# A change to a kernel

A Trainium2 kernel in raw Bass. Each change is traced through the code before it is run; then its result is given, and at the end why.

## The inputs

From the reference program:

~~~python
kernel_name = 'mk_gnn_resnorm_d2_gnn_r16_06e600'
~~~

The reference program's inputs, by name, type and shape:

~~~text
x: float32 [3125, 128]
src: int32 [100000]
dst: int32 [100000]
L0_gnn_W_self1: float32 [128, 128]
L0_gnn_W_neigh1: float32 [128, 128]
L0_gnn_b1: float32 [128]
L0_gnn_W_self2: float32 [128, 128]
L0_gnn_W_neigh2: float32 [128, 128]
L0_gnn_b2: float32 [128]
L1_gnn_W_pre0: float32 [256, 128]
L1_gnn_b_pre0: float32 [128]
L1_gnn_W_post0: float32 [1664, 128]
L1_gnn_b_post0: float32 [128]
L1_gnn_W_lin0: float32 [128, 128]
L1_gnn_b_lin0: float32 [128]
L1_gnn_ln_w0: float32 [128]
L1_gnn_ln_b0: float32 [128]
L1_gnn_W_pre1: float32 [256, 128]
L1_gnn_b_pre1: float32 [128]
L1_gnn_W_post1: float32 [1664, 128]
L1_gnn_b_post1: float32 [128]
L1_gnn_W_lin1: float32 [128, 128]
L1_gnn_b_lin1: float32 [128]
L1_gnn_ln_w1: float32 [128]
L1_gnn_ln_b1: float32 [128]
~~~

## The kernel

This version passes the check below. Parts that the changes do not touch are left out, as marked.

~~~python
import concourse.bass as bass
from concourse import mybir
from contextlib import ExitStack
F32 = mybir.dt.float32
I32 = mybir.dt.int32
BF16 = mybir.dt.bfloat16
F16 = mybir.dt.float16
ALU = mybir.AluOpType
ACT = mybir.ActivationFunctionType
AX = mybir.AxisListType
P = 128
F = 128
N = 3125
E = 100000
NT = -(-N // P)
LAST = N - (NT - 1) * P
WIN = 14
STEPS = 784
NIT = STEPS // (2 * WIN)
# ... lines 20 to 22 left out
NG = 5
GT = NT // NG
BIG = 3.0e38
OUT_OF_RANGE = 1.0e6
EPS = 1.0e-5
# ... lines 28 to 33 left out
MAX_COUNT = 250
REC_PAD = WINDOW
# ... lines 36 to 50 stand in the diff
               w_pre1, b_pre1, w_post1, b_post1, w_lin1, b_lin1, ln_w1, ln_b1, out):
    ctx = ExitStack()
    with ctx:
        def sb(name, shape, dt=F32):
            return ctx.enter_context(nc.sbuf_tensor(name, shape, dt))
# ... lines 56 to 62 stand in the diff
        spill = nc.dram_tensor("spill", [P, NT * 2 * F], F32).ap()
        X = sb("X", [P, NT, F])
        H = sb("H", [P, NT, F])
        C = sb("C", [P, NT, F])
        Y = sb("Y", [P, NT, F])
        MS = sb("MS", [P, 2, NT, F])
        MEAN, STD = MS[:, 0], MS[:, 1]
        big = sb("big", [P, NT * 3 * F])
        XS = big[:].bitcast(BF16).rearrange("p (a c f) -> p a c f", c=3, f=2 * F)
        EXT = big[:, 0:NT * 2 * F].rearrange("p (a f) -> p a f", f=2 * F)
        A = sb("A", [P, 2, NT, P], BF16)
        rows = sb("rows", [P, 2, WIN, F])
        rowsf = rows[:].rearrange("p w s f -> p (w s f)")
# ... lines 76 to 80 left out
        weights = sb("weights", [P, NW, F])
        vectors = sb("vectors", [P, NV, F])
        ident = sb("ident", [P, P])
        ones = sb("ones", [P, P])
        runm = sb("runm", [P, 3, P])
        cin = sb("cin", [P, 2, P + 1])
# ... lines 87 to 100 stand in the diff
        hot_c = histf[:, o:o + ONE * CODES // 2].bitcast(BF16).rearrange("p (t c) -> p t c", c=CODES)
# ... lines 102 to 141 left out
        recpad = yf[:, GT * NS:GT * NS + 2 * WT]
        chunks = big[:].bitcast(I32)[:, 0:NT * SAMPLE].rearrange("p (a b) -> p a b", b=SAMPLE)
# ... lines 144 to 154 stand in the diff
        dst_in = sem("dst_in")
# ... lines 156 to 174 left out
        table_ready = sem("table_ready")
        table_in = sem("table_in")
        table_done = sem("table_done")
# ... lines 178 to 186 left out
        sums_out = sem("sums_out")
        class ScanSems:
            def __init__(self, name):
                self.staged = sem(name + "staged")
# ... lines 191 to 197 left out
                self.carry_turned = sem(name + "carry_turned")
# ... lines 199 to 218 stand in the diff
        evac = sem("evac")
        out_ready = sem("out_ready")
        out_stored = sem("out_stored")
# ... lines 222 to 226 left out
        def _(sp):
# ... lines 228 to 246 left out
            sp.dma_start(X[0:LAST, NT - 1, :], x[(NT - 1) * P:N, :]).then_inc(x_in, 16)
# ... lines 248 to 252 left out
            with nc.allow_non_contiguous_dma(reason="one value for each slice"):
# ... lines 254 to 259 stand in the diff
                    sp.wait_ge(sems.stored[w], 16)
            sp.wait_ge(rec_out, 32)
            sp.wait_ge(starts_in, 16)
            with sp.Fori(0, NT) as b:
                sp.wait_ge(windows_read, b * 2 + 2)
                for j in range(PER_BLOCK):
                    e = sp.value_load(startrow[0:1, bass.ds(b * PER_BLOCK + j, 1)], min_val=0, max_val=E)
# ... lines 267 to 273 stand in the diff
                    for w in range(2):
                        sp.wait_ge(z.scan_ops, it * (4 * WIN) + (SCAN0 + 2 * WIN * (2 * NIT * g + w + 1)))
                        sp.dma_start(hist_v[:, bass.ds((it * 2 + w) * (WIN * 2 * F), WIN * 2 * F)],
                                     hist[:, w].rearrange("p s f -> p (s f)")).then_inc(z.stored[w], 16)
            def general_sums(g):
                with sp.If(flagged(sp)):
                    if g == 1:
                        sp.wait_ge(table_ready, 1)
                        sp.dma_start(tables[0].rearrange("(b p) f -> p b f", p=P), H[:]).then_inc(table_in, 16)
                    if g > 1:
                        sp.wait_ge(spill_ready, g - 1)
                        sp.dma_start(spill, EXT.rearrange("p a f -> p (a f)")).then_inc(spilled, 16)
                    store_history(general, g)
                    if g > 1:
                        sp.wait_ge(unspill_ready, g - 1)
                        sp.dma_start(EXT.rearrange("p a f -> p (a f)"), spill).then_inc(spilled, 16)
# ... lines 290 to 304 stand in the diff
                act.dma_start(weights[:, at, :], w).then_inc(weights_in, 16)
            for l, w in enumerate((w_pre0, w_pre1)):
                act.dma_start(weights[:, W_PRE[l]:W_PRE[l] + 2, :], w.rearrange("(a p) f -> p a f", p=P))\
                    .then_inc(weights_in, 16)
            for l, w in enumerate((w_post0, w_post1)):
                at = W_POST[l]
                act.dma_start(weights[:, at, :], w[0:F, :]).then_inc(weights_in, 16)
# ... lines 312 to 315 left out
            for i, v in enumerate((b1, b2, b_pre0, b_post0, b_lin0, ln_w0, ln_b0, b_pre1, b_post1, b_lin1,
                                   ln_w1, ln_b1)):
                act.dma_start(vectors[:, i, :], v.partition_broadcast(P)).then_inc(weights_in, 16)
# ... lines 319 to 324 stand in the diff
                act.wait_ge(a_stored[w], 16)
            asked = [0]
            def function(o, i, func):
                asked[0] += 1
                act.wait_ge(act_ask, asked[0])
                nc.scalar.activation(o, i, func).then_inc(act_did, 1)
            def take_sums(k, b, bank, width):
# ... lines 332 to 334 left out
                c.then_inc(sums_out, 1)
            def make_block(b, slot, first=False):
                act.wait_ge(summed, b + 1)
                act.wait_ge(a_stored[slot], (b - slot) * 8 + 16)
# ... lines 339 to 363 left out
            def dense(d):
                n = ITEMS[d]
                with act.Fori(0, NG) as g:
                    for q in range(n):
                        act.wait_ge(turned, g * n + (ITEM_BASE[d] + q))
                        act.wait_ge(product, g * n + (ITEM_BASE[d] + max(q - 1, 0)))
                        nc.scalar.copy(lhs[:, q % 2, :], turnf[:, 0:GT * P]).then_inc(copied, 1)
            def squares_of(z, g):
                with act.Fori(0, NIT) as it:
                    for w in range(2):
                        act.wait_ge(z.landed[w], it * (16 * WIN) + 16 * WIN * (NIT * g + 1))
                        act.wait_ge(z.scan_ops, it * (4 * WIN) + (SCAN0 + 2 * WIN * (2 * NIT * g + w - 1)))
# ... lines 376 to 389 stand in the diff
            make_block(0, 0, first=True)
            with act.Fori(0, NT // 2) as i:
# ... lines 392 to 400 left out
            dense("sage1")
            function(M2, M1, ACT.Sqrt)
# ... lines 403 to 413 stand in the diff
            nc.gpsimd.memset(shift, 0.0).then_inc(pool_chain, 1)
# ... lines 415 to 441 left out
            def gather(z, g, table):
# ... lines 443 to 452 left out
                for w in range(2):
                    pool.wait_ge(z.stored[w], 16 * (1 + NIT * (g + 1)))
# ... lines 455 to 464 left out
                for b in range(NT):
# ... lines 466 to 472 stand in the diff
                        pool.wait_ge(table_in, 16)
                    gather(general, g, (x, tables[0], tables[1], tables[2])[g])
# ... lines 475 to 481 stand in the diff
        def _(pe):
# ... lines 483 to 488 stand in the diff
            pe.wait_ge(pe_go, 2)
            nc.tensor.matmul(acc[:, 3, 0:P], tiny[:, 4:5].to_broadcast([P, P]), ident[:],
# ... lines 491 to 498 left out
            def add_block(k, b, bank, slot, width, a0, a1):
                if a0 == 0:
                    pe.wait_ge(sums_out, b + (NT * k + 1))
# ... lines 502 to 538 left out
            def carries(z, g):
                pe.wait_ge(z.scan_ops, SCAN0 + 4 * WIN * NIT * (g + 1))
# ... lines 541 to 543 left out
                pe.wait_ge(z.carry, g + 1)
# ... lines 545 to 561 stand in the diff
                        m.then_inc(turned, 1)
                        pe.wait_ge(copied, g * n + (ITEM_BASE[d] + q + 1))
                        if q == 0:
                            pe.wait_ge(evac, g * EVAC[d] + EVAC_BASE[d])
                        c0, c1, first, final = at[q]
                        for t in range(GT):
                            m = nc.tensor.matmul(acc[:, t, c0:c1], lhs[:, q % 2, t * P:(t + 1) * P],
                                                 weights[:, rhs[q]:rhs[q] + (c1 - c0) // F, :]
                                                 .rearrange("p a f -> p (a f)"), start=first, stop=final)
                        m.then_inc(product, 1)
            flat = lambda t: t[:].rearrange("p a f -> p (a f)")
# ... lines 573 to 576 left out
            general_sums(1)
# ... lines 578 to 592 stand in the diff
            chain = [0]
            link_sem = [dve_chain]
            def link(ins):
                chain[0] += 1
                ins.then_inc(link_sem[0], 1)
                dve.wait_ge(link_sem[0], chain[0])
            asks = [0]
            def ask():
                asks[0] += 1
                dve.sem_inc(act_ask, 1)
                dve.wait_ge(act_did, asks[0])
            def over_f(t):
                return t.unsqueeze(2).to_broadcast([P, NT, F])
            def over_n(i, n=NT):
                return vectors[:, i, :].unsqueeze(1).to_broadcast([P, n, F])
# ... lines 608 to 610 left out
            dve.sem_inc(padded, 1)
            dve.sem_inc(main.scan_ops, SCAN0)
# ... lines 613 to 618 stand in the diff
            dve.sem_inc(zeroed, 1)
            link(v.memset(fix[:, 0, :], 0.0))
# ... lines 621 to 631 left out
            dve.sem_inc(pe_go, 1)
# ... lines 633 to 680 left out
            dve.sem_inc(pe_go, 1)
# ... lines 682 to 694 left out
            for g in range(NG):
                link(v.tensor_tensor(jc, chunks[:, g * GT:(g + 1) * GT, :],
                                     NODE[:, g * GT:(g + 1) * GT].unsqueeze(2).to_broadcast([P, GT, SAMPLE]),
# ... lines 698 to 705 stand in the diff
            def parts(t, at, rest):
                link(v.tensor_copy(XS[:, :, 0, at:at + F], t))
# ... lines 708 to 714 left out
            link(v.tensor_reduce(tiny[:, 1:2], M0, AX.X, ALU.max))
# ... lines 716 to 721 stand in the diff
            link(v.tensor_scalar(DEGC, DEGC, 1.0, None, ALU.add))
# ... lines 723 to 726 left out
            dve.sem_inc(pe_go, 1)
# ... lines 728 to 731 left out
            dve.sem_inc(flag_ready, 1)
            dve.sem_inc(parts_ready, 1)
# ... lines 734 to 752 left out
            link(v.reciprocal(ATT, LOGD))
# ... lines 754 to 759 stand in the diff
                    link(v.tensor_copy(stage[:, w, :], idx[:, w * WIN:(w + 1) * WIN]))
                dve.sem_inc(z.staged, 2)
                dve.sem_inc(z.start, 1)
# ... lines 763 to 769 stand in the diff
                            dve.wait_ge(z.squared, it * 2 + (2 * NIT * g + w + 1))
                        dve.wait_ge(z.stored[w], it * 16 + 16 * (1 + NIT * g))
                        for s in range(WIN):
                            done = it * (4 * WIN) + (SCAN0 + 4 * WIN * NIT * g + 2 * WIN * w + 2 * s - 1)
                            last = hist[:, w, s - 1, :] if s else hist[:, 1 - w, WIN - 1, :]
                            k = (it * 2 + w) * WIN + s
                            second = squares if kind == SUM else rows
# ... lines 777 to 780 left out
                            v.scalar_tensor_tensor(hist[:, w, s, F:2 * F], last[:, F:2 * F],
                                                   col[:, bass.ds(k, 1)], second[:, w, s, :], o0b, o2)\
# ... lines 783 to 788 stand in the diff
                    link(v.tensor_tensor_scan(cin[:, h, 1:P + 1], runm[:, m, :], turn[:, h, 0:P], 0.0,
                                              o0, op))
                dve.sem_inc(z.carry, 1)
                dve.wait_ge(z.carry_turned, g + 1)
                dve.wait_ge(z.first_in, 16 * (g + 1))
                for h, op in ((0, o1), (1, o2)):
# ... lines 795 to 829 stand in the diff
                return t[:].rearrange("p a f -> p (a f)")[:, bass.ds(g * (GT * F), GT * F)]\
                    .rearrange("p (a f) -> p a f", f=F)
            def add_bias(d, dest, bias):
                evacuate(d, lambda g: v.tensor_tensor(tiles(dest, g), acc[:, :, 0:F], over_n(bias, GT), ALU.add)
                         .then_inc(evac, 1))
            def layernorm(t):
                link(v.tensor_reduce(M0, t[:], AX.X, ALU.add))
                link(v.tensor_scalar(M0, M0, 1.0 / F, None, ALU.mult))
                link(v.tensor_tensor(t[:], t[:], over_f(M0), ALU.subtract))
                sq = EXT[:, :, 0:F]
                link(v.tensor_tensor(sq, t[:], t[:], ALU.mult))
                link(v.tensor_reduce(M1, sq, AX.X, ALU.add))
                link(v.tensor_scalar(M1, M1, 1.0 / F, EPS, ALU.mult, ALU.add))
# ... lines 843 to 849 stand in the diff
            dve.sem_inc(table_ready, 1)
# ... lines 851 to 927 stand in the diff
        'L1_gnn_b_post1', 'L1_gnn_W_lin1', 'L1_gnn_b_lin1', 'L1_gnn_ln_w1', 'L1_gnn_ln_b1']
# ... lines 929 to 941 left out
~~~

## The check

Each version is built for the chip and then run in the instruction-level simulator with its race detector on. The run must end, and the outputs must be finite and agree with the reference within bounds. A version can fail by a data race, a semaphore race, a deadlock, NaN or inf, wrong values, a read of memory that it has not written, or a refusal by the build. The simulator fills memory that was never written with NaN and refuses most reads of bytes that still belong to an earlier tile.

## Change 1, to the kernel above

~~~diff
--- before.py
+++ after.py
@@ -36,15 +36,19 @@
 FLAG_FROM = 0.5
 assert NT * PER_BLOCK * CODES < 2 ** 24
 SUM, EXTREME = 0, 1
-DENSE = ["sage0", "sage1", "pre0", "post0", "pre1", "post1"]
-ITEMS = {"sage0": 2, "sage1": 2, "pre0": 1, "post0": 6, "pre1": 1, "post1": 6}
+DENSE = ["sage0", "sage1", "pre0", "pre1"]
+ITEMS = {"sage0": 2, "sage1": 2, "pre0": 1, "pre1": 1}
 ITEM_BASE = {d: 1 + NG * sum(ITEMS[c] for c in DENSE[:i]) for i, d in enumerate(DENSE)}
-EVAC = {"sage0": 1, "sage1": 1, "pre0": 2, "post0": 2, "pre1": 2, "post1": 2}
+EVAC = {"sage0": 1, "sage1": 1, "pre0": 2, "pre1": 2}
 EVAC_BASE = {d: 1 + NG * sum(EVAC[c] for c in DENSE[:i]) for i, d in enumerate(DENSE)}
 W_SAGE, W_PRE, W_LIN, W_POST = [0, 2], [4, 6], [8, 9], [10, 23]
 NW = 36
 V_B, V_BPRE, V_BPOST, V_BLIN, V_LNW, V_LNB = [0, 1], [2, 7], [3, 8], [4, 9], [5, 10], [6, 11]
 NV = 12
+SLOT = [0, 1, 2, 1, 2]
+LAG = 2
+PRE = GT
+assert GT == 5 and NT % 2 == 1 and NT // 2 + 1 <= NIT - NIT // 2
 SCAN0 = 4 * WIN
 def gnn_kernel(nc, x, src, dst, w_self1, w_neigh1, b1, w_self2, w_neigh2, b2,
                w_pre0, b_pre0, w_post0, b_post0, w_lin0, b_lin0, ln_w0, ln_b0,
@@ -56,7 +60,7 @@
         def sem(name):
             return ctx.enter_context(nc.semaphore(name))
         tables = [nc.dram_tensor(f"table{i}", [NT * P, F], F32).ap() for i in range(3)]
-        history = nc.dram_tensor("history", [P * STEPS, 2 * F], F32).ap()
+        history = nc.dram_tensor("history", [P * STEPS + 1, 2 * F], F32).ap()
         records = nc.dram_tensor("records", [(P * STEPS + REC_PAD) * 2], F32).ap()
         starts = nc.dram_tensor("starts", [2 * P], I32).ap()
         counts = nc.dram_tensor("counts", [NT, P, NT * P], BF16).ap()
@@ -87,14 +91,21 @@
         fix = sb("fix", [P, 2, 2 * F])
         small = sb("small", [P, 16, NT])
         tiny = sb("tiny", [P, 32])
+        stats = sb("stats", [P, 2, GT, 2])
         icol = sb("icol", [P, 3, NT], I32)
         fixI = sb("fixI", [P, 1], I32)
         flagI = sb("flagI", [1, 1], I32)
         lhs = rowsf[:, 0:2 * GT * P].rearrange("p (a b) -> p a b", a=2)
-        scratch = rowsf[:, 0:NT * F].rearrange("p (a b) -> p a b", b=F)
+        lhs_ext = rowsf[:, 0:3 * 2 * P].rearrange("p (a b) -> p a b", a=3)
+        lhs_u = rowsf[:, 6 * P:9 * P].rearrange("p (a b) -> p a b", a=3)
+        staged = rowsf[:, 9 * P:9 * P + 2 * GT * F].rearrange("p (s t f) -> p s t f", s=2, f=F)
+        bn = rowsf[:, 9 * P + 2 * GT * F:9 * P + 2 * GT * F + 6]
         squares = MS[:].rearrange("p m a f -> p (m a f)")[:, 0:2 * WIN * F]\
             .rearrange("p (w s f) -> p w s f", w=2, s=WIN)
         keep = A[:].rearrange("p s a d -> p (s a d)").bitcast(F32)[:, 0:STEPS]
+        af = A[:].rearrange("p s a d -> p (s a d)").bitcast(F32)
+        operands = af[:, STEPS:STEPS + 4 * F].rearrange("p (q f) -> p q f", q=4)
+        operandsT = af[:, STEPS + 4 * F:STEPS + 8 * F].rearrange("p (q f) -> p q f", q=4)
         ONE = WT * 2
         hot_s = histf[:, 0:ONE * P // 2].bitcast(BF16).rearrange("p (h c t) -> p h c t", h=2, t=WT)
         o = ONE * P // 2
@@ -144,11 +155,12 @@
         nodeI, chunkI, endI = (icol[:, i, :] for i in range(3))
         wchunkI = fix[:, 1, 0:4].bitcast(I32)
         wstartI = fix[:, 1, 4:6].bitcast(I32)
-        (NODE, CNT, CHUNK, LE, LT, HAS, DEGC, RDEG, LOGD, AMP, ATT, M0, M1, M2, LOG1) = \
-            [small[:, i, :] for i in range(15)]
+        (NODE, CNT, CHUNK, LE, LT, HAS, DEGC, RDEG, LOGD, AMP, ATT, M0, M1, M2, LOG1, RSTD) = \
+            [small[:, i, :] for i in range(16)]
         acc = ctx.enter_context(nc.psum_tensor("acc", [P, GT, 512], F32))
         turn = ctx.enter_context(nc.psum_tensor("turn", [P, 2, 512], F32))
         turnf = turn[:].rearrange("p a b -> p (a b)")
+        turn_u = ctx.enter_context(nc.psum_tensor("turn_u", [P, 3, P], F32))
         consts = sem("consts")
         pool_chain = sem("pool_chain")
         x_in = sem("x_in")
@@ -199,20 +211,39 @@
                 self.first_in = sem(name + "first_in")
                 self.fixed = sem(name + "fixed")
                 self.fix_out = sem(name + "fix_out")
-                self.ext_in = sem(name + "ext_in")
+                self.ext_in = [sem(name + f"ext_in{i}") for i in range(NG)]
+                self.means = sem(name + "means")
+                self.varied = sem(name + "varied")
+                self.rooted = sem(name + "rooted")
+                self.part_turned = sem(name + "part_turned")
+                self.part_copied = sem(name + "part_copied")
+                self.part_product = sem(name + "part_product")
+                self.partial = sem(name + "partial")
+                self.combined = sem(name + "combined")
                 self.start = sem(name + "start")
         main = ScanSems("x_")
         general = ScanSems("g_")
-        general_ask = sem("general_ask")
-        general_did = sem("general_did")
         general_chain = [sem(f"general_chain{g}") for g in range(4)]
         zeroed = sem("zeroed")
         spill_ready = sem("spill_ready")
         spilled = sem("spilled")
         unspill_ready = sem("unspill_ready")
         dense_in = sem("dense_in")
+        zero_row = sem("zero_row")
+        post_chain = [sem("post_chain0"), sem("post_chain1")]
+        ext_turned = sem("ext_turned")
+        ext_copied = sem("ext_copied")
+        ext_product = sem("ext_product")
         u_ready = sem("u_ready")
-        loop_chain = sem("loop_chain")
+        lin_turned = sem("lin_turned")
+        lin_copied = sem("lin_copied")
+        lin_product = sem("lin_product")
+        lin_out = sem("lin_out")
+        bn_ready = sem("bn_ready")
+        root_ask = sem("root_ask")
+        root_did = sem("root_did")
+        h_ready = sem("h_ready")
+        rows_ready = sem("rows_ready")
         turned = sem("turned")
         copied = sem("copied")
         product = sem("product")
@@ -254,6 +285,8 @@
                 sp.dma_start(starts.rearrange("(t p) -> p t", p=P), wstartI).then_inc(starts_out, 16)
             sp.wait_ge(starts_out, 16)
             sp.dma_start(startrow, starts.rearrange("(a k) -> a k", a=1)).then_inc(starts_in, 16)
+            sp.dma_start(history[P * STEPS:P * STEPS + 1, :], fix[0:1, 0, :]).then_inc(zero_row, 16)
+            sp.wait_ge(zero_row, 16)
             for sems in (main, general):
                 for w in range(2):
                     sp.dma_start(history[0:P, 0:P], ident[:]).then_inc(sems.stored[w], 16)
@@ -267,7 +300,7 @@
                     sp.dma_start(win[:, j].rearrange("p t c -> p (t c)"),
                                  records[bass.ds(e * 2, WINDOW * 2)].rearrange("(p q) -> p q", p=P))\
                         .then_inc(win_in[j], 16)
-            hist_v = history.rearrange("(p k) f -> p (k f)", k=STEPS)
+            hist_v = history[0:P * STEPS].rearrange("(p k) f -> p (k f)", k=STEPS)
             def store_history(z, g):
                 sp.wait_ge(z.start, g + 1)
                 with sp.Fori(0, NIT) as it:
@@ -290,15 +323,19 @@
             general_sums(0)
             general_sums(1)
             for l in range(2):
-                sp.wait_ge(table_ready, 2 + l)
-                sp.dma_start(tables[1 + l].rearrange("(b p) f -> p b f", p=P), Y[:]).then_inc(table_done, 16)
+                for g in range(NG):
+                    sp.wait_ge(rows_ready, NG * l + g + 1)
+                    sp.dma_start(tables[1 + l].rearrange("(b p) f -> p b f", p=P)[:, g * GT:(g + 1) * GT],
+                                 Y[:, g * GT:(g + 1) * GT]).then_inc(table_done, 16)
                 store_history(main, l)
                 general_sums(2 + l)
-            sp.wait_ge(out_ready, 1)
-            sp.dma_start(out[0:(NT - 1) * P, :].rearrange("(b p) f -> p b f", p=P), Y[:, 0:NT - 1, :])\
-                .then_inc(out_stored, 16)
+            for g in range(NG):
+                sp.wait_ge(out_ready, g + 1)
+                last = min((g + 1) * GT, NT - 1)
+                sp.dma_start(out[g * GT * P:last * P, :].rearrange("(b p) f -> p b f", p=P),
+                             Y[:, g * GT:last, :]).then_inc(out_stored, 16)
             sp.dma_start(out[(NT - 1) * P:N, :], Y[0:LAST, NT - 1, :]).then_inc(out_stored, 16)
-            sp.wait_ge(out_stored, 32)
+            sp.wait_ge(out_stored, 16 * (NG + 1))
         @block.scalar
         def _(act):
             for w, at in ((w_self1, 0), (w_neigh1, 1), (w_self2, 2), (w_neigh2, 3), (w_lin0, 8), (w_lin1, 9)):
@@ -319,6 +356,8 @@
             act.sem_inc(copied, 1)
             act.sem_inc(counted, 2)
             act.sem_inc(sums_out, 2)
+            act.sem_inc(ext_copied, PRE)
+            act.sem_inc(lin_copied, PRE)
             act.wait_ge(zeroed, 1)
             for w in range(2):
                 act.dma_start(counts[0, :, 0:P], A[:, w, 0, :]).then_inc(a_stored[w], 16)
@@ -376,14 +415,59 @@
                         nc.scalar.activation(squares[:, w].rearrange("p s f -> p (s f)"),
                                              rows[:, w].rearrange("p s f -> p (s f)"), ACT.Square)\
                             .then_inc(z.squared, 1)
-            general_asked = [0]
+            def tile(t, b):
+                return t.rearrange("p a f -> p (a f)")[:, bass.ds(b * F, F)]
+            def partials(z, l):
+                if l == 0:
+                    act.sem_inc(z.part_copied, 1)
+                with act.Fori(0, NT) as b:
+                    act.wait_ge(z.part_turned, b + (NT * l + 1))
+                    rdeg = RDEG[:, bass.ds(b, 1)]
+                    nc.scalar.activation(operands[:, 0], tile(MEAN, b), ACT.Copy, scale=rdeg)
+                    nc.scalar.activation(operands[:, 2], tile(MEAN, b), ACT.Square, scale=rdeg)
+                    nc.scalar.activation(operands[:, 1], tile(C[:], b), ACT.Copy, scale=HAS[:, bass.ds(b, 1)])
+                    nc.scalar.copy(operands[:, 3], tile((X, H)[l][:], b)).then_inc(z.means, 1)
+                    act.wait_ge(z.varied, b * 2 + (NT * 2 * l + 2))
+                    nc.scalar.activation(operands[:, 2], operands[:, 2], ACT.Sqrt).then_inc(z.rooted, 1)
+                    act.wait_ge(z.part_turned, b + (NT * l + 2))
+                    act.wait_ge(z.part_product, b + (NT * l + 1))
+                    nc.scalar.copy(operandsT.rearrange("p q f -> p (q f)"), acc[:, 3, :])\
+                        .then_inc(z.part_copied, 1)
             def general_sums(g):
                 with act.If(flagged(act)):
                     squares_of(general, g)
                     if g > 1:
-                        general_asked[0] += 1
-                        act.wait_ge(general_ask, general_asked[0])
-                        nc.scalar.activation(STD, STD, ACT.Sqrt).then_inc(general_did, 1)
+                        partials(general, g - 2)
+            def post(l):
+                def root(group):
+                    act.wait_ge(root_ask, group + 1)
+                    nc.scalar.activation(M2[:, 0:GT], M1[:, 0:GT], ACT.Sqrt).then_inc(root_did, 1)
+                def copy_u(b, t):
+                    act.wait_ge(lin_turned, b + (NT * l + 1))
+                    act.wait_ge(lin_product, b + (NT * l - 1 + PRE))
+                    nc.scalar.copy(lhs_u[:, SLOT[t % GT], :], turn_u[:, SLOT[t % GT], :]).then_inc(lin_copied, 1)
+                def group(g, first=False):
+                    for t in range(GT):
+                        b = g * GT + t
+                        act.wait_ge(ext_turned, b + (NT * l + 1))
+                        act.wait_ge(ext_product, b + (NT * l - 1 + PRE))
+                        nc.scalar.copy(lhs_ext[:, SLOT[t], :], turnf[:, SLOT[t] * 2 * P:(SLOT[t] + 1) * 2 * P])\
+                            .then_inc(ext_copied, 1)
+                        if t == 2 and not first:
+                            root(asked_roots(g, 0))
+                        if t == 4 and l == 1 and not first:
+                            root(asked_roots(g, 1))
+                        if t >= LAG or not first:
+                            copy_u(b - LAG, t - LAG)
+                def asked_roots(g, second):
+                    return (g - 1) + 0 if l == 0 else g * 2 + (NG - 2 + second)
+                group(0, first=True)
+                with act.Fori(1, NG) as g:
+                    group(g)
+                for t in range(GT - LAG, GT):
+                    copy_u(NT - GT + t, t)
+                for second in range(l + 1):
+                    root(asked_roots(NG, second))
             counts_v = counts.rearrange("b p q -> p b q")
             function(LOGD, DEGC, ACT.Ln)
             function(LOG1, M0, ACT.Ln)
@@ -403,11 +487,9 @@
             for l in range(2):
                 dense(f"pre{l}")
                 sums(2 + l, 2 * F)
-                function(STD, STD, ACT.Sqrt)
+                partials(main, l)
                 general_sums(2 + l)
-                dense(f"post{l}")
-                function(M2, M1, ACT.Sqrt)
-            function(M2, M1, ACT.Sqrt)
+                post(l)
         @block.gpsimd
         def _(pool):
             nc.gpsimd.memset(ident[:], 0.0).then_inc(pool_chain, 1)
@@ -466,7 +548,7 @@
                     nc.gpsimd.indirect_dma_start(
                         out=EXT[:, b, :], out_offset=None, in_=history,
                         in_offset=bass.IndirectOffsetOnAxis(ap=endI[:, b:b + 1], axis=0))\
-                        .then_inc(z.ext_in, 16)
+                        .then_inc(z.ext_in[b // GT], 16)
             def general_sums(g):
                 with pool.If(flagged(pool)):
                     if g == 1:
@@ -475,7 +557,7 @@
             general_sums(0)
             general_sums(1)
             for l in range(2):
-                pool.wait_ge(table_done, 16 * (1 + l))
+                pool.wait_ge(table_done, 16 * NG * (1 + l))
                 gather(main, l, tables[1 + l])
                 general_sums(2 + l)
         @block.tensor
@@ -483,6 +565,8 @@
             pe.sem_inc(product, 1)
             pe.sem_inc(tallied, 2)
             pe.sem_inc(summed, 2)
+            pe.sem_inc(ext_product, PRE)
+            pe.sem_inc(lin_product, PRE)
             pe.wait_ge(consts, 9)
             pe.wait_ge(pe_go, 1)
             nc.tensor.matmul(acc[:, 0, 0:NS], ones[0:1, :], sampF, start=True, stop=True).then_inc(small_mm, 1)
@@ -545,17 +629,75 @@
                 for h in range(2):
                     t = nc.tensor.transpose(turn[:, h, P:2 * P], cin[:, h, 0:P], ident[:])
                 t.then_inc(z.carry_turned, 1)
+            def partials(z, l):
+                if l == 0:
+                    pe.sem_inc(z.part_turned, 1)
+                    pe.sem_inc(z.part_product, 1)
+                w = W_POST[l]
+                with pe.Fori(0, NT) as b:
+                    pe.wait_ge(z.rooted, b + (NT * l + 1))
+                    pe.wait_ge(z.part_copied, b + (NT * l + 1))
+                    for q in range(4):
+                        m = nc.tensor.transpose(acc[:, 3, q * P:(q + 1) * P], operands[:, q], ident[:])
+                    m.then_inc(z.part_turned, 1)
+                    pe.wait_ge(z.part_copied, b + (NT * l + 2))
+                    pe.wait_ge(z.partial, b + (NT * l + 1))
+                    for i, (q, at) in enumerate(((0, 1), (1, 4), (1, 7), (2, 10))):
+                        nc.tensor.matmul(acc[:, 2, 0:3 * F], operandsT[:, q],
+                                         weights[:, w + at:w + at + 3, :].rearrange("p a f -> p (a f)"),
+                                         start=i == 0, stop=False)
+                    nc.tensor.matmul(acc[:, 2, 0:F], operandsT[:, 3], weights[:, w, :], start=False, stop=True)\
+                        .then_inc(z.part_product, 1)
+            def post(l):
+                w = W_POST[l]
+                bt = NT * l
+                def turn_ext(b):
+                    if b % GT == 0:
+                        pe.wait_ge(main.ext_in[b // GT], 16 * GT * (l + 1))
+                    pe.wait_ge(ext_copied, bt + b - 1 + PRE)
+                    slot = SLOT[b % GT]
+                    for h in range(2):
+                        m = nc.tensor.transpose(turnf[:, (slot * 2 + h) * P:(slot * 2 + h + 1) * P],
+                                                EXT[:, b, h * F:(h + 1) * F], ident[:])
+                    m.then_inc(ext_turned, 1)
+                turn_ext(0)
+                for b in range(NT + LAG):
+                    if b + 1 < NT:
+                        turn_ext(b + 1)
+                    if b < NT:
+                        pe.wait_ge(ext_copied, bt + b + 1 + PRE)
+                        pe.wait_ge(lin_out, bt + b - GT + 1 + PRE)
+                        for h in range(2):
+                            m = nc.tensor.matmul(acc[:, b % GT, 0:3 * F],
+                                                 lhs_ext[:, SLOT[b % GT], h * P:(h + 1) * P],
+                                                 weights[:, w + 4 + 3 * h:w + 7 + 3 * h, :]
+                                                 .rearrange("p a f -> p (a f)"), start=h == 0, stop=h == 1)
+                        m.then_inc(ext_product, 1)
+                    j = b - LAG + 1
+                    if 0 <= j < NT:
+                        pe.wait_ge(u_ready, bt + j + 1)
+                        pe.wait_ge(lin_copied, bt + j - 1 + PRE)
+                        nc.tensor.transpose(turn_u[:, SLOT[j % GT], :], STD[:, j, :], ident[:])\
+                            .then_inc(lin_turned, 1)
+                    j = b - LAG
+                    if j >= 0:
+                        pe.wait_ge(lin_copied, bt + j + 1 + PRE)
+                        nc.tensor.matmul(acc[:, j % GT, 3 * F:4 * F], lhs_u[:, SLOT[j % GT], :],
+                                         weights[:, W_LIN[l], :], start=True, stop=True).then_inc(lin_product, 1)
             def general_sums(g):
                 with pe.If(flagged(pe)):
                     carries(general, g)
-            def dense(k, d, sources, rhs, at):
+                    if g > 1:
+                        partials(general, g - 2)
+            def dense(k, d, sources, rhs, at, gate=None):
                 n = ITEMS[d]
-                pe.wait_ge(dense_in, k + 1)
+                if gate is None:
+                    pe.wait_ge(dense_in, k + 1)
                 for g in range(NG):
                     for q in range(n):
                         pe.wait_ge(copied, g * n + (ITEM_BASE[d] + q))
-                        if d.startswith("post") and q == n - 1:
-                            pe.wait_ge(u_ready, g + (1 + NG * (d == "post1")))
+                        if gate is not None:
+                            pe.wait_ge(gate, g + 1)
                         for t in range(GT):
                             m = nc.tensor.transpose(turnf[:, t * P:(t + 1) * P],
                                                     sources[q][:, (g * GT + t) * F:(g * GT + t + 1) * F], ident[:])
@@ -578,15 +720,13 @@
             dense(1, "sage1", [flat(H), flat(MEAN)], [W_SAGE[1], W_SAGE[1] + 1],
                   [(0, F, True, False), (0, F, False, True)])
             for l, inp in ((0, X), (1, H)):
-                dense(2 + 2 * l, f"pre{l}", [flat(inp)], [W_PRE[l]], [(0, 2 * F, True, True)])
+                dense(2 + l, f"pre{l}", [flat(inp)], [W_PRE[l]], [(0, 2 * F, True, True)],
+                      h_ready if l else None)
                 sums(2 + l, 2 * F)
+                partials(main, l)
                 carries(main, l)
                 general_sums(2 + l)
-                w = W_POST[l]
-                dense(3 + 2 * l, f"post{l}", [flat(MEAN), flat(inp), flat(Y), flat(C), flat(STD), flat(STD)],
-                      [w + 1, w, w + 4, w + 7, w + 10, W_LIN[l]],
-                      [(0, 3 * F, True, False), (0, F, False, False), (0, 3 * F, False, False),
-                       (0, 3 * F, False, False), (0, 3 * F, False, True), (3 * F, 4 * F, True, True)])
+                post(l)
         @block.vector
         def _(dve):
             v = nc.vector
@@ -613,6 +753,7 @@
             dve.sem_inc(general.scan_ops, SCAN0)
             dve.sem_inc(evac, 1)
             dve.sem_inc(windows_read, 2)
+            dve.sem_inc(lin_out, PRE)
             dve.sem_inc(onehots, 1)
             link(v.memset(recpad, -1.0))
             link(v.memset(A[:, :, 0, :], 0.0))
@@ -698,8 +839,6 @@
                                      ALU.is_le))
                 link(v.tensor_reduce(CNT[:, g * GT:(g + 1) * GT], jc, AX.X, ALU.add))
             link(v.scalar_tensor_tensor(LE, CHUNK, float(SAMPLE), CNT, ALU.mult, ALU.add))
-            link(v.tensor_scalar(M0, LE, -1.0, 0.0, ALU.add, ALU.max))
-            link(v.tensor_copy(endI, M0))
             dve.sem_inc(pe_go, 1)
             dve.wait_ge(x_in, 32)
             dve.wait_ge(rec_out, 32)
@@ -716,6 +855,10 @@
             link(v.tensor_scalar(tiny[:, 1:2], tiny[:, 1:2], float(MAX_COUNT), None, ALU.is_gt))
             link(v.tensor_tensor(tiny[:, 1:2], tiny[:, 1:2], wcnt[:, 0:1], ALU.add))
             link(v.tensor_scalar(HAS, M0, 0.0, None, ALU.is_gt))
+            link(v.tensor_scalar(CNT, LE, -1.0 - P * STEPS, None, ALU.add))
+            link(v.tensor_tensor(CNT, CNT, HAS, ALU.mult))
+            link(v.tensor_scalar(CNT, CNT, float(P * STEPS), None, ALU.add))
+            link(v.tensor_copy(endI, CNT))
             link(v.tensor_scalar(DEGC, M0, 1.0, None, ALU.max))
             link(v.reciprocal(RDEG, DEGC))
             link(v.tensor_tensor(RDEG, RDEG, HAS, ALU.mult))
@@ -754,6 +897,30 @@
             link(v.tensor_scalar(ATT, ATT, avg, None, ALU.mult))
             dve.wait_ge(weights_in, 16 * 28)
             dve.wait_ge(sums_out, NT + 2)
+            def tile(t, b):
+                return t.rearrange("p a f -> p (a f)")[:, bass.ds(b * F, F)]
+            def front(z, l, b):
+                dve.wait_ge(z.means, b + (NT * l + 1))
+                v.tensor_tensor(operands[:, 0], operands[:, 0], operands[:, 1], ALU.add)
+                v.scalar_tensor_tensor(operands[:, 2], tile(STD, b), RDEG[:, bass.ds(b, 1)], operands[:, 2],
+                                       ALU.mult, ALU.subtract).then_inc(z.varied, 1)
+                dve.wait_ge(z.varied, b * 2 + (NT * 2 * l + 1))
+                v.tensor_scalar(operands[:, 2], operands[:, 2], 0.0, EPS, ALU.max, ALU.add).then_inc(z.varied, 1)
+            def combine(u, bank, b, add, step):
+                step(v.tensor_tensor(u, acc[:, bank, 0:F], add, ALU.add))
+                step(v.scalar_tensor_tensor(u, acc[:, bank, F:2 * F], AMP[:, bass.ds(b, 1)], u,
+                                            ALU.mult, ALU.add))
+                step(v.scalar_tensor_tensor(u, acc[:, bank, 2 * F:3 * F], ATT[:, bass.ds(b, 1)], u,
+                                            ALU.mult, ALU.add))
+            def back(z, l, b):
+                dve.wait_ge(z.part_product, b + (NT * l + 2))
+                n = [0]
+                def step(ins):
+                    n[0] += 1
+                    ins.then_inc(z.combined, 1)
+                    dve.wait_ge(z.combined, b * 3 + (NT * 3 * l + n[0]))
+                combine(tile(STD, b), 2, b, vectors[:, V_BPOST[l], :], step)
+                dve.sem_inc(z.partial, 1)
             def scan(z, g, kind):
                 link(v.memset(hist[:, 1, WIN - 1, :], 0.0))
                 for w in range(2):
@@ -763,7 +930,7 @@
                 col = keep if kind == SUM else neg
                 o0, o0b = (ALU.mult, ALU.mult) if kind == SUM else (ALU.add, ALU.subtract)
                 o1, o2 = (ALU.add, ALU.add) if kind == SUM else (ALU.max, ALU.min)
-                with dve.Fori(0, NIT) as it:
+                def windows(it, fronts=(None, None), backs=(None, None)):
                     for w in range(2):
                         dve.wait_ge(z.landed[w], it * (16 * WIN) + 16 * WIN * (NIT * g + 1))
                         if kind == SUM:
@@ -783,6 +950,23 @@
                                 .then_inc(z.scan_ops, 1)
                         v.tensor_copy(stage[:, w, :], idx[:, bass.ds((it * 2 + w + 2) * WIN, WIN)])\
                             .then_inc(z.staged, 1)
+                        if backs[w] is not None:
+                            back(z, g, backs[w])
+                        if fronts[w] is not None:
+                            front(z, g, fronts[w])
+                if kind == SUM:
+                    with dve.Fori(0, NIT) as it:
+                        windows(it)
+                else:
+                    half = NIT // 2
+                    with dve.Fori(0, half) as it:
+                        windows(it)
+                    windows(half, (0, 1), (None, 0))
+                    with dve.Fori(half + 1, half + NT // 2) as it:
+                        windows(it, ((it - half) * 2, (it - half) * 2 + 1), ((it - half) * 2 - 1, (it - half) * 2))
+                    windows(half + NT // 2, (NT - 1, None), (NT - 2, NT - 1))
+                    for it in range(half + NT // 2 + 1, NIT):
+                        windows(it)
                 dve.wait_ge(z.tail_turned, g + 1)
                 for h, op in ((0, o1), (1, o2)):
                     m = 0 if kind == SUM else 1 + h
@@ -795,35 +979,41 @@
                     link(v.tensor_tensor(fix[:, 1, h * F:(h + 1) * F], fix[:, 0, h * F:(h + 1) * F],
                                          turn[:, h, P:2 * P], op))
                 dve.sem_inc(z.fixed, 1)
-            general_asks = [0]
             link_base = [0]
-            def general_sums(g, after):
+            def general_sums(g):
                 before = chain[0]
                 chain[0] = 0
                 link_sem[0] = general_chain[g]
                 with dve.If(flagged(dve)):
                     if g > 1:
-                        dve.wait_ge(main.ext_in, 16 * NT * (g - 1))
+                        for i in range(NG):
+                            dve.wait_ge(main.ext_in[i], 16 * GT * (g - 1))
                         dve.sem_inc(spill_ready, 1)
                         dve.wait_ge(spilled, 16 * (2 * (g - 2) + 1))
                     for w in range(2):
                         dve.wait_ge(a_stored[w], 16 * (1 + (NT + 1 - w) // 2))
                     link(v.tensor_scalar(keep, neg[:], 0.0, None, ALU.is_equal))
                     scan(general, g, SUM)
-                    dve.wait_ge(general.ext_in, 16 * NT * (g + 1))
+                    for i in range(NG):
+                        dve.wait_ge(general.ext_in[i], 16 * GT * (g + 1))
                     link(v.tensor_copy(MEAN, EXT[:, :, 0:F]))
                     link(v.tensor_copy(STD, EXT[:, :, F:2 * F]))
                     if g > 1:
                         dve.sem_inc(unspill_ready, 1)
                         dve.wait_ge(spilled, 16 * (2 * (g - 2) + 2))
-                    after()
+                        if g == 2:
+                            dve.sem_inc(general.partial, 1)
+                        with dve.Fori(0, NT) as b:
+                            front(general, g - 2, b)
+                            back(general, g - 2, b)
                 chain[0] = before
                 link_sem[0] = dve_chain
             def evacuate(d, step):
                 n, m = ITEMS[d], EVAC[d]
-                dve.sem_inc(dense_in, 1)
+                if d != "pre1":
+                    dve.sem_inc(dense_in, 1)
                 with dve.Fori(0, NG) as g:
-                    dve.wait_ge(product, g * n + (ITEM_BASE[d] + n - d.startswith("post")))
+                    dve.wait_ge(product, g * n + (ITEM_BASE[d] + n))
                     step(g)
                 dve.wait_ge(evac, EVAC_BASE[d] + NG * m)
             def tiles(t, g):
@@ -843,7 +1033,7 @@
                 ask()
                 link(v.reciprocal(M0, M2))
                 link(v.tensor_tensor(t[:], t[:], over_f(M0), ALU.mult))
-            general_sums(0, lambda: None)
+            general_sums(0)
             link(v.tensor_tensor(MEAN, MEAN, over_f(RDEG), ALU.mult))
             add_bias("sage0", H, V_B[0])
             link(v.tensor_scalar(H[:], H[:], 0.0, None, ALU.max))
@@ -851,77 +1041,105 @@
             parts(H[:], 0, Y[:])
             dve.sem_inc(parts_ready, 1)
             dve.wait_ge(sums_out, 2 * NT + 2)
-            general_sums(1, lambda: None)
+            general_sums(1)
             link(v.tensor_tensor(MEAN, MEAN, over_f(RDEG), ALU.mult))
             add_bias("sage1", Y, V_B[1])
             link(v.tensor_tensor(X[:], X[:], Y[:], ALU.add))
             layernorm(X)
+            def post(l):
+                bt = NT * l
+                sem_, n = post_chain[l], [0]
+                def make(per, start):
+                    n[0] = 0
+                    def step(ins, g):
+                        n[0] += 1
+                        ins.then_inc(sem_, 1)
+                        dve.wait_ge(sem_, g * per + (start + n[0]))
+                    return step
+                def u_of(b, t, step, g):
+                    dve.wait_ge(ext_product, b + (bt + 1 + PRE))
+                    combine(tile(STD, b), t, b, tile(STD, b), lambda ins: step(ins, g))
+                    dve.sem_inc(u_ready, 1)
+                def moments(t, second, step, g):
+                    step(v.bn_stats(bn, staged[:, second, t, :]), g)
+                    dve.sem_inc(bn_ready, 1)
+                    step(v.bn_aggr(stats[:, second, t, :], bn), g)
+                def out_of_bank(b, bank, step, g):
+                    dve.wait_ge(lin_product, b + (bt + 1 + PRE))
+                    step(v.tensor_tensor(staged[:, 0, bank, :], acc[:, bank, 3 * F:4 * F],
+                                         vectors[:, V_BLIN[l], :], ALU.add), g)
+                    dve.sem_inc(lin_out, 1)
+                    moments(bank, 0, step, g)
+                def ask_root(second, step, g):
+                    step(v.tensor_scalar(M1[:, 0:GT], stats[:, second, :, 1], EPS, None, ALU.add), g)
+                    dve.sem_inc(root_ask, 1)
+                def normalise(dest, second, asked, step, g):
+                    dve.wait_ge(root_did, asked + 1)
+                    step(v.reciprocal(RSTD[:, 0:GT], M2[:, 0:GT]), g)
+                    for t in range(GT):
+                        step(v.tensor_scalar(dest[:, t, :], staged[:, second, t, :], stats[:, second, t, 0:1],
+                                             RSTD[:, t:t + 1], ALU.subtract, ALU.mult), g)
+                def finish(g0, asked, step, g):
+                    y = staged[:, 0]
+                    normalise(y, 0, asked, step, g)
+                    step(v.tensor_tensor(y, y, over_n(V_LNW[l], GT), ALU.mult), g)
+                    step(v.tensor_tensor(y, y, over_n(V_LNB[l], GT), ALU.add), g)
+                    if l == 0:
+                        step(v.scalar_tensor_tensor(tiles(H, g0), y, 0.0, tiles(X, g0), ALU.max, ALU.add), g)
+                        dve.sem_inc(h_ready, 1)
+                    else:
+                        step(v.tensor_tensor(staged[:, 1], y, tiles(X, g0), ALU.add), g)
+                        for t in range(GT):
+                            moments(t, 1, step, g)
+                        ask_root(1, step, g)
+                def asked_roots(g, second):
+                    return g - 1 if l == 0 else g * 2 + (NG - 2 + second)
+                def group(g, step, first=False):
+                    for t in range(GT):
+                        u_of(g * GT + t, t, step, g)
+                        if t == LAG and not first:
+                            finish(g - 1, asked_roots(g, 0), step, g)
+                        if t >= LAG or not first:
+                            out_of_bank(g * GT + (t - LAG), (t - LAG) % GT, step, g)
+                        if t == LAG - 1 and not first:
+                            ask_root(0, step, g)
+                        if t == LAG + 2 and not first and l == 1:
+                            normalise(tiles(Y, g - 1), 1, asked_roots(g, 1), step, g)
+                            dve.sem_inc(out_ready, 1)
+                opening = GT * 3 + (GT - LAG) * 3
+                per = GT * 6 + 1 + (6 + 3) + l * (2 * GT + 1 + 6)
+                group(0, make(0, 0), first=True)
+                assert n[0] == opening
+                with dve.Fori(1, NG) as g:
+                    group(g, make(per, opening - per))
+                    assert n[0] == per
+                step = make(0, opening + per * (NG - 1))
+                for t in range(GT - LAG, GT):
+                    out_of_bank(NT - GT + t, t, step, 0)
+                ask_root(0, step, 0)
+                finish(NG - 1, asked_roots(NG, 0), step, 0)
+                if l == 1:
+                    normalise(tiles(Y, NG - 1), 1, asked_roots(NG, 1), step, 0)
+                    dve.sem_inc(out_ready, 1)
+            dve.sem_inc(main.partial, 1)
             for l, inp in ((0, X), (1, H)):
                 d = f"pre{l}"
                 def split(g):
                     v.tensor_tensor(tiles(C, g), acc[:, :, 0:F], over_n(V_BPRE[l], GT), ALU.add)\
                         .then_inc(evac, 1)
                     v.tensor_copy(tiles(Y, g), acc[:, :, F:2 * F]).then_inc(evac, 1)
+                    dve.wait_ge(evac, g * EVAC[d] + (EVAC_BASE[d] + EVAC[d]))
+                    dve.sem_inc(rows_ready, 1)
                 evacuate(d, split)
-                dve.sem_inc(table_ready, 1)
                 parts(Y[:], 0, MEAN)
                 link(v.tensor_tensor(STD, Y[:], Y[:], ALU.mult))
                 parts(STD, F, MEAN)
                 dve.sem_inc(parts_ready, 1)
                 scan(main, l, EXTREME)
-                def statistics():
-                    link(v.tensor_tensor(MEAN, MEAN, over_f(RDEG), ALU.mult))
-                    link(v.tensor_tensor(STD, STD, over_f(RDEG), ALU.mult))
-                    link(v.tensor_tensor(scratch, MEAN, MEAN, ALU.mult))
-                    link(v.tensor_tensor(STD, STD, scratch, ALU.subtract))
-                    link(v.tensor_scalar(STD, STD, 0.0, EPS, ALU.max, ALU.add))
-                dve.wait_ge(sums_out, NT * (3 + l) + 2)
-                statistics()
-                ask()
-                link(v.tensor_tensor(C[:], C[:], over_f(HAS), ALU.mult))
-                link(v.tensor_tensor(MEAN, MEAN, C[:], ALU.add))
-                def again():
-                    statistics()
-                    general_asks[0] += 1
-                    dve.sem_inc(general_ask, 1)
-                    dve.wait_ge(general_did, general_asks[0])
-                    link(v.tensor_tensor(MEAN, MEAN, C[:], ALU.add))
-                general_sums(2 + l, again)
-                dve.wait_ge(main.ext_in, 16 * NT * (l + 1))
-                for h, dest in ((0, Y), (1, C)):
-                    link(v.tensor_tensor(EXT[:, :, h * F:(h + 1) * F], EXT[:, :, h * F:(h + 1) * F],
-                                         over_f(HAS), ALU.mult))
-                    link(v.tensor_tensor(dest[:], EXT[:, :, h * F:(h + 1) * F], C[:], ALU.add))
-                d = f"post{l}"
-                def finish(g):
-                    u = tiles(STD, g)
-                    v.tensor_tensor(u, acc[:, :, 0:F], over_n(V_BPOST[l], GT), ALU.add).then_inc(loop_chain, 1)
-                    for j, scaler in ((1, AMP), (2, ATT)):
-                        sc = scaler[:, bass.ds(g * GT, GT)].unsqueeze(2).to_broadcast([P, GT, F])
-                        tmp = EXT[:, 0:GT, (j - 1) * F:j * F]
-                        v.tensor_tensor(tmp, acc[:, :, j * F:(j + 1) * F], sc, ALU.mult).then_inc(loop_chain, 1)
-                    n0 = 5 * NG * l
-                    dve.wait_ge(loop_chain, g * 5 + (n0 + 3))
-                    v.tensor_tensor(u, u, EXT[:, 0:GT, 0:F], ALU.add).then_inc(loop_chain, 1)
-                    dve.wait_ge(loop_chain, g * 5 + (n0 + 4))
-                    v.tensor_tensor(u, u, EXT[:, 0:GT, F:2 * F], ALU.add).then_inc(loop_chain, 1)
-                    dve.wait_ge(loop_chain, g * 5 + (n0 + 5))
-                    dve.sem_inc(u_ready, 1)
-                    dve.sem_inc(evac, 1)
-                    dve.wait_ge(product, g * ITEMS[d] + (ITEM_BASE[d] + ITEMS[d]))
-                    v.tensor_tensor(tiles(Y, g), acc[:, :, 3 * F:4 * F], over_n(V_BLIN[l], GT), ALU.add)\
-                        .then_inc(evac, 1)
-                evacuate(d, finish)
-                layernorm(Y)
-                link(v.tensor_tensor(Y[:], Y[:], over_n(V_LNW[l]), ALU.mult))
-                link(v.tensor_tensor(Y[:], Y[:], over_n(V_LNB[l]), ALU.add))
-                if l == 0:
-                    link(v.tensor_scalar(Y[:], Y[:], 0.0, None, ALU.max))
-                    link(v.tensor_tensor(H[:], Y[:], X[:], ALU.add))
-            link(v.tensor_tensor(Y[:], Y[:], H[:], ALU.add))
-            link(v.tensor_tensor(Y[:], Y[:], X[:], ALU.add))
-            layernorm(Y)
-            dve.sem_inc(out_ready, 1)
+                if l == 1:
+                    link(v.tensor_tensor(X[:], X[:], H[:], ALU.add))
+                general_sums(2 + l)
+                post(l)
 _INS = ['x', 'src', 'dst', 'L0_gnn_W_self1', 'L0_gnn_W_neigh1', 'L0_gnn_b1', 'L0_gnn_W_self2', 'L0_gnn_W_neigh2',
         'L0_gnn_b2', 'L1_gnn_W_pre0', 'L1_gnn_b_pre0', 'L1_gnn_W_post0', 'L1_gnn_b_post0', 'L1_gnn_W_lin0',
         'L1_gnn_b_lin0', 'L1_gnn_ln_w0', 'L1_gnn_ln_b0', 'L1_gnn_W_pre1', 'L1_gnn_b_pre1', 'L1_gnn_W_post1',
~~~

### Trace

1. Hunks in order.
   - Constants: post0 and post1 leave DENSE, ITEMS and EVAC. New names are SLOT=[0,1,2,1,2], LAG=2 and PRE=5.
   - `history` gains one row.
   - New SBUF: `stats`; views of `rowsf` (lhs_ext, lhs_u, staged, bn); views of A (operands, operandsT). `small` gives RSTD.
   - New PSUM: `turn_u` [P,3,P].
   - New semaphores: means, varied, rooted, part_*, partial, combined, zero_row, post_chain*, ext_*, lin_*, bn_ready, root_*, h_ready, rows_ready. `ext_in` is split by group.
   - Sync queue: a zero row is stored, and table and output stores go group by group.
   - Scalar: `partials` and `post`. Pool: `ext_in[b // GT]` and a new table_done count.
   - Tensor: `partials`, `post`, and a gated `dense`.
   - Vector: endI is recomputed, front/back run inside the second half of the extreme scan, and `post` is pipelined per tile.

2. Space. PSUM: acc takes 5 banks, turn 2, and turn_u 3·128·4 = 1536 bytes, so 1 bank. That is 8 of 8. `rowsf` holds 2·14·128 = 3584 words and bn ends at 1152+1280+6 = 2438. A holds 3200 fp32 words and operandsT ends at 784+1024 = 1808. All of these fit.

3. endI. CNT = (LE−1−100352)·HAS + 100352, so an empty node reads row P·STEPS, which is the zero row. All values are below 2^24. The row comes from `fix[0:1, 0, :]`, which is memset before the chain that leads to starts_out. The sync queue waits on zero_row before it goes on.

4. Scan split. NIT=28 and half=14. Trip 14 runs front 0, back 0, front 1. Trip 15 runs back 1, front 2, back 2, front 3. Trip 25 runs back 21, front 22, back 22, front 23. Trip 26 runs back 23, front 24, back 24. Trip 27 is plain. All 25 tiles are served once.

5. `partials`, l=0, b=0. part_turned, part_product, part_copied and main.partial all start at 1. Scalar writes operands and raises means. Vector raises varied twice. Scalar waits for 2 and raises rooted. Tensor transposes into bank 3 and part_turned becomes 2. Scalar copies bank 3 and part_copied becomes 2. Tensor waits for that, then multiplies into bank 2, and Vector reads bank 2 after part_product reaches 2. Reads and writes of banks 2 and 3 are ordered. Tile 24 ends with every count at 26, which is where l=1 starts.

6. Does the removed `sums_out` wait leave STD unordered for Vector? Vector waits on `means`, which Scalar raises after its last take_sums in a FIFO queue. That closes it, given completion in queue order on Scalar.

7. Only columns 0:F of bank 2 get stop=True in `partials`. The Trainium skill's PSUM page says the last flag has no observable effect on hardware, so on a chip F:3F reads correctly after the wait.

8. `post` counts. Product b waits `lin_out` at bt+b−4+5, so out_of_bank(b−5) is done before its acc bank is rewritten. The matmul for lin j needs u_ready j+1, so combine has read 0:3F before `start=True` clears that bank's bits. acc is ordered by bank.

9. Roots. For l=0 group 1, Vector asks at t=1 and waits at t=2, and Scalar serves at t=2 after the ext copy. That copy needs only Tensor progress which does not hang on `finish`. For l=1, asked_roots(1,0) = 5 follows the five roots of l=0, and the second request is served at t=4 before copy_u of t=2, which matches Vector's normalise at t=4. No cycle appears.

10. pre1 after post(0). Does Tensor write acc[:,4,0:2F] while Vector reads acc[:,4,3F:4F]? Its evac wait is already met, but it also waits on `copied`, which Scalar raises after the last root, and Vector asks for that root after all out_of_bank calls. Closed. pre1 writes lhs words 0:640 only, below staged at 1152.

11. `turn` in post. The views are `turnf[:, (slot*2+h)*P : ...]`. Slot 0 is columns 0–255 and slot 1 is columns 256–511. Both lie in the first 512-column bank. Slot 2 is columns 512–767, in the second bank.

12. Can Scalar read slot 0 while Tensor writes slot 1? turn_ext(0) raises ext_turned to 1, so Scalar's copy of tile 0 may start. Tensor then enters b=0 and calls turn_ext(1), whose wait is `pe.wait_ge(ext_copied, bt + b - 1 + PRE)` = 0+1−1+5 = 5. That value is the head start from `act.sem_inc(ext_copied, PRE)`. Copy 0 would raise it to 6, and nothing requires 6 here. The wait for 6 comes only afterwards, before the product of tile 0.

13. So the transposes of tile 1 into columns 256–511 and Scalar's read of columns 0–255 are unordered, in one bank and all four quadrants. The Trainium skill's PSUM page says such a pair collides even at disjoint columns and must be guarded by bank and quadrant. ext_in[0] covers tiles 0–4, so it adds no delay between tiles 0 and 1. The same happens at tiles 5, 10, 15 and 20. The pairs 1→2, 2→1 and 2→0 are in different banks.

14. `turn_u` is one bank for all three slots. Turn j waits `lin_copied` ≥ bt+j−1+5, so copies up to j−2 are done and copy j−1 may be running. Turn 1 needs u_ready 2, which Vector raises after ext_product 2. That product needs Scalar's ext copy of tile 1, not copy_u(0), which Scalar runs at t=2. Copy_u(0) and turn 1 are unordered too, in the same bank.

15. The byte ranges of steps 13 and 14 are disjoint, so the values themselves stay right if only bytes were compared. Groups, counts and algebra hold elsewhere.

16. Weighing. The one fault found is the missing order by PSUM bank, first between turn_ext(1) and the copy of tile 0 in post(0), then in turn_u. It follows directly from the wait values and recurs in every group. The forecast is a PSUM bank conflict; the remaining doubt is whether the detector judges PSUM by bank or by bytes.

Verdict before the run: it fails with a data race (chance of passing: 42 in 100).

### Result

The version failed with a data race.

~~~text
PsumBankConflict: PSUM bank conflict (core 0): Activation READ(turn) and the earlier PE WRITE(turn) both use PSUM bank 5, partitions 0-31, and nothing orders them: the earlier instruction is PE instruction #7113 and engine Activation is only synchronized with PE instructions through #7111.
Prior Instruction I-4223 :  PE Matmult out=[dt.float32@turn_set+384:[[1024, 128], [1, 128]]] in=[dt.float32@ident_set:[[128, 128], [1, 128]], dt.float32@big_set+384:[[9600, 128], [1, 128]]] start_tensor_calc=True stop_tensor_calc=True is_transpose=True tile_size=(128, 128) tile_position=(0, 0)  update:S[ext_turned]++1
Current Instruction I-1113 : ACT TensorCopy wait:S[ext_product]>=4 out=[dt.float32@rows_set:[[3584, 128], [1, 256]]] in=[dt.float32@turn_set:[[1024, 128], [1, 256]]]  update:S[ext_copied]++1
~~~

## Trying a fix

Steps 12 and 13 found it: the Activation READ(turn) is tile 0's copy, the PE WRITE(turn), #7113, is turn_ext(1) at +384, both in bank 5. Tiles 5, 10, 15 and 20 repeat it. Step 14's turn_u slip needs the same wait for the preceding copy.

~~~diff
--- before.py
+++ after.py
@@ -655,5 +655,5 @@
                     if b % GT == 0:
                         pe.wait_ge(main.ext_in[b // GT], 16 * GT * (l + 1))
-                    pe.wait_ge(ext_copied, bt + b - 1 + PRE)
+                    pe.wait_ge(ext_copied, bt + b - 1 + (b % GT == 1) + PRE)
                     slot = SLOT[b % GT]
                     for h in range(2):
@@ -677,5 +677,5 @@
                     if 0 <= j < NT:
                         pe.wait_ge(u_ready, bt + j + 1)
-                        pe.wait_ge(lin_copied, bt + j - 1 + PRE)
+                        pe.wait_ge(lin_copied, bt + j + PRE)
                         nc.tensor.transpose(turn_u[:, SLOT[j % GT], :], STD[:, j, :], ident[:])\
                             .then_inc(lin_turned, 1)
~~~

turn_ext(1) now waits for 6, so copy 0 ends before the shared bank is written; every turn_u transpose waits for the preceding copy. Each awaited copy needs only transposes, products and root requests from earlier Tensor steps, so no cycle should arise, including the second root of l=1. Space and increments are unchanged. The remaining risk is a fault later in post or in layer 1, for instance in the reuse of A, whose loads are left out. Chance of passing: 77 in 100.

The patched version passed the check.

The pass confirms both waits together, without a deadlock; neither hunk was run alone, and the patched version was not run on a chip. The root requests named in the try come from Vector, not from Tensor; Vector raises them after it has read what earlier Tensor steps wrote. It cures the fault: `(b % GT == 1)` adds order only where two neighbouring tiles share a bank. Given up is the overlap of a copy with the next transpose there and throughout `turn_u`, whose three slots no longer overlap. Alternating banks in `turn` would instead move the wait to each group's first tile.

## Why change 1 failed

The deciding rule, in the message and on the Trainium skill's PSUM page, is order by bank and quadrant, not by bytes. Before the change, `dense` waited on `copied` for every earlier copy before it wrote `turnf` again, so none of its transposes met a pending copy by Scalar.

A chip could be harmed: per that page, a TensorE write and a ScalarE read that overlap in time in one bank and quadrant collide even at disjoint columns, and colliding reads mostly return wrong data (not run).

The trace in hindsight. Steps 11–13 decided it and hold; the wait value 5 follows from the code. Step 5 is false where it says "Tile 24 ends with every count at 26": part_turned, part_copied, part_product and partial end at 26, but means and rooted end at 25, varied at 50 and combined at 75, each fitting its l=1 waits. Step 3's ordering of the memset and step 6's take_sums rest on left-out lines. The result settles step 16's doubt: the detector judges by bank. Step 14's "ext_product 2" leaves out the head start: the wait value there is 7. Step 14's second fault was not reached by the failing run. The patched version closes it with the wait `bt + j + PRE`, which requires copy j−1.

To carry over. When a change pipelines TensorE writes against another engine's reads through several slots of a PSUM tensor, map each slot to its 2 KiB bank, and check that the wait before each write, less its head start, covers every pending read of that bank in the quadrants that it writes.
